# A change to a kernel

A Trainium2 kernel in raw Bass. Each change is traced through the code before it is run; then its result is given, and at the end why.

## The inputs

From the reference program:

~~~python
kernel_name = 'mk_decoder_postln_d4_seqx_r8_c1f794'
~~~

The reference program's inputs, by name, type and shape:

~~~text
x: float32 [32, 64, 256]
ctx_2048: float32 [32, 64, 256]
L0_attn_Wq: float32 [256, 256]
L0_attn_bq: float32 [256]
L0_attn_Wk: float32 [128, 256]
L0_attn_bk: float32 [128]
L0_attn_Wv: float32 [128, 256]
L0_attn_bv: float32 [128]
L0_attn_Wo: float32 [256, 256]
L0_attn_bo: float32 [256]
L0_attn_rand_matrix: float32 [8, 16]
L0_xattn_w: float32 [256]
L0_xattn_u: float32 [256]
L0_ffn_gate_w: float32 [16, 256]
L0_ffn_w_gate_up: float32 [16, 256, 352]
L0_ffn_w_down: float32 [16, 176, 256]
L0_ffn_shared_gate_up: float32 [256, 704]
L0_ffn_shared_down: float32 [352, 256]
L1_attn_W_qkvz: float32 [256, 12288]
L1_attn_W_ba: float32 [256, 64]
L1_attn_conv_w: float32 [8192, 4]
L1_attn_dt_bias: float32 [32]
L1_attn_A_log: float32 [32]
L1_attn_norm_weight: float32 [128]
L1_attn_W_out: float32 [4096, 256]
L1_xattn_Wq: float32 [256, 256]
L1_xattn_Wk: float32 [256, 256]
L1_xattn_Wv: float32 [256, 256]
L1_ffn_w1: float32 [1024, 256]
L1_ffn_b1: float32 [1024]
L1_ffn_w2: float32 [256, 1024]
L1_ffn_b2: float32 [256]
L2_attn_Wq: float32 [256, 1024]
L2_attn_Wk: float32 [256, 1024]
L2_attn_Wv: float32 [256, 2048]
L2_attn_Wg: float32 [256, 2048]
L2_attn_Ws: float32 [256, 1024]
L2_attn_Wo: float32 [2048, 256]
L2_attn_g_norm_weight: float32 [128]
L2_xattn_decay: float32 []
L2_xattn_W_in: float32 [256, 256]
L2_xattn_b_in: float32 [256]
L2_xattn_W_out: float32 [256, 256]
L2_xattn_b_out: float32 [256]
L2_xattn_gamma: float32 [256]
L2_xattn_beta: float32 [256]
L2_ffn_gate_w: float32 [64, 256]
L2_ffn_gu_w: float32 [64, 128, 256]
L2_ffn_dp_w: float32 [64, 256, 64]
L2_ffn_sh_gate_w: float32 [64, 256]
L2_ffn_sh_up_w: float32 [64, 256]
L2_ffn_sh_down_w: float32 [256, 64]
L2_ffn_sh_gate1_w: float32 [1, 256]
L3_attn_Wq: float32 [256, 256]
L3_attn_bq: float32 [256]
L3_attn_Wk: float32 [256, 256]
L3_attn_bk: float32 [256]
L3_attn_Wv: float32 [256, 256]
L3_attn_bv: float32 [256]
L3_attn_Wo: float32 [256, 256]
L3_attn_bo: float32 [256]
L3_ffn_W_router: float32 [256, 8]
L3_ffn_We_gate: float32 [8, 256, 176]
L3_ffn_We_up: float32 [8, 256, 176]
L3_ffn_We_down: float32 [8, 176, 256]
L3_ffn_Ws_gate: float32 [256, 352]
L3_ffn_Ws_up: float32 [256, 352]
L3_ffn_Ws_down: float32 [352, 256]
~~~

## The kernel

This version passes the check below. Parts that the changes do not touch are left out, as marked.

~~~python
from contextlib import ExitStack
import numpy as np
import concourse.bass as bass
from concourse import mybir
P = 128
SEQ = 64
BATCH = 32
D = 256
NTOK = BATCH * SEQ
TILES = NTOK // P
KC = D // P
BLK = 512
NBLK = NTOK // BLK
TPB = BLK // P
LN_EPS = 1e-5
F32, I32 = mybir.dt.float32, mybir.dt.int32
ALU = mybir.AluOpType
ACT = mybir.ActivationFunctionType
AX = mybir.AxisListType
# ... lines 20 to 22 left out
WIDTH = {"f0": 176, "f2": 64, "f3": 176}
# ... lines 24 to 43 left out
    def sb(self, name, shape, kind=F32):
        return self.ctx.enter_context(self.nc.sbuf_tensor(f"{self.name}_{name}", list(shape), kind))
    def ps(self, name, shape):
        return self.ctx.enter_context(self.nc.psum_tensor(f"{self.name}_{name}", list(shape), F32))
    def sem(self, name):
        self.sems.append(self.sem_ctx.enter_context(self.nc.semaphore(f"{self.name}_{name}")))
        return self.sems[-1]
class Count:
    def __init__(self, eng, sem, per=0, turn=0):
        self.eng, self.sem, self.per, self.turn, self.n = eng, sem, per, turn, 0
# ... lines 54 to 65 left out
def rows(ap, n):
    p, m = ap.shape
    return ap.rearrange("p (o m) -> p o m", o=1).to_broadcast([p, n, m])
# ... lines 69 to 81 left out
    def __init__(self, st, u=""):
# ... lines 83 to 86 left out
def normalise(dve, step, N, g, signal):
# ... lines 88 to 98 left out
    for t in range(TPB):
        ins = dve.tensor_scalar(N.s[:, t, :], N.s[:, t, :], N.mean[:, t:t + 1], N.rstd[:, t:t + 1],
# ... lines 101 to 108 left out
def residual_norm(nc, G, tag, out=None):
    W = TPB
    with Stage(nc, f"ln{tag}") as st:
# ... lines 112 to 115 left out
        dve_step, var_ready, std_ready, scaled, normed, last_normed, turned, last_turned, stored = G.norm_sems
        out_stored = G.out_stored
# ... lines 118 to 120 left out
        each, tile_base, last_base, turn_base, last_turn = G.roots, G.tiles_normed, G.norms * W, G.groups_turned, G.norms
        nth = lambda g: each + groups.index(g) + 1
        of = lambda g: slice(g * W, (g + 1) * W)
        with nc.Block() as block:
# ... lines 125 to 174 left out
            def _(act):
# ... lines 176 to 178 left out
                def normalise(g):
                    act.wait_ge(scaled, nth(g))
                    for t in range(g * W, (g + 1) * W):
                        act.activation(G.x_tok[:, t, :], G.x_tok[:, t, :], ACT.Identity,
                                       bias=shift[:, t:t + 1], scale=rstd[:, t:t + 1]).then_inc(normed, 1)
                def keep(g):
# ... lines 185 to 188 left out
                    act.copy(G.xT[:, 0, g * BLK:(g + 1) * BLK], pT[g][:, 0, :]).then_inc(stored, 1)
# ... lines 190 to 204 left out
            if out is None:
                @block.tensor
                def _(pe):
                    def turn(g, signal):
                        for t in range(W):
                            if g == LAST:
                                pe.wait_ge(last_normed, last_base + t + 1)
                            else:
                                pe.wait_ge(normed, tile_base + g * W + t + 1)
# ... lines 214 to 227 left out
            else:
                @block.sync
                def _(sp):
                    for g in (0, 1, LAST, 2) if whole else groups:
# ... lines 232 to 235 left out
                        else:
                            sp.wait_ge(normed, tile_base + (g + 1) * W)
                        sp.dma_start(out[:, of(g), :], G.x_tok[:, of(g), :]).then_inc(out_stored, 16)
                    sp.wait_ge(out_stored, len(groups) * 16)
# ... lines 240 to 267 left out
        self.E, self.top = E, top
        self.logits, self.combine = st.sb("logits", [P, TILES, width]), st.sb("combine", [P, TILES, E + 1])
# ... lines 270 to 272 left out
def mark_best(dve, step, R, value, first_gate=None):
    for t in range(TILES):
        last = dve.max(R.best[:, t, :], value[:, t, 0:R.E])
# ... lines 276 to 281 left out
        last = dve.match_replace(R.left[:, t, :], R.best[:, t, :], value[:, t, 0:R.E], -3.0e38)
# ... lines 283 to 291 left out
def route_groups(dve, step, R, groups, first_gate):
    NG, KEEP, SCALE = 4, 2, 16.0
    best, cmp, tie, rank, keep, before = groups
# ... lines 295 to 297 left out
    mine = best[:, :, :].rearrange("p t (e o) -> p t e o", o=1).to_broadcast(full)
# ... lines 299 to 314 left out
def route_wide(dve, step, R, first_gate):
    E = R.E
# ... lines 317 to 325 left out
def gated_experts(nc, G, tag, d, out=None):
    W, WO = d[f"{tag}_in_w"], d[f"{tag}_out_w"]
    FT = W.shape[0]
    E = EXPERTS[tag]
# ... lines 330 to 333 left out
    N = NBLK * FT
    comb = nc.dram_tensor(f"{tag}_comb", (E1, NTOK), F32, kind="Internal").ap()
    with Stage(nc, tag, G.owed) as st:
        R = Route(st, E, TOP, EW)
# ... lines 338 to 342 left out
        ring = lambda name, shape, deep: [st.sb(f"{name}{u}", shape) for u in range(deep)]
# ... lines 344 to 346 left out
        py = [st.ps(f"py{u}", [P, TPB, D]) for u in range(2)]
# ... lines 348 to 365 left out
        var_ready, std_ready, scaled, normed, turned_x, kept_low, kept_high, out_sent = (
            st.sem(m) for m in ("var_ready", "std_ready", "scaled", "normed", "turned_x", "kept_low", "kept_high", "out_sent"))
        tiles = lambda b: range(b * TPB, (b + 1) * TPB)
# ... lines 369 to 373 left out
        with nc.Block() as block:
            @block.sync
            def _(sp):
# ... lines 377 to 405 left out
                sp.dma_start(comb[:, BLK:NTOK], combT[:, BLK:NTOK]).then_inc(comb_rest, 16)
                for i in range(LAG, N + LAG):
# ... lines 408 to 416 left out
                    if out is not None and b is not None:
                        sp.wait_ge(normed, b + 1)
                        sp.dma_start(out[:, b * TPB:(b + 1) * TPB, :], G.x_tok[:, b * TPB:(b + 1) * TPB, :]).then_inc(out_sent, 16)
                if out is not None:
                    sp.wait_ge(out_sent, (NBLK - 1) * 16)
            @block.tensor
            def _(pe):
# ... lines 424 to 467 left out
                def turn_group(b):
                    pe.wait_ge(normed, b + 1)
# ... lines 470 to 487 left out
            def _(act):
                act.wait_ge(R.shifted, 1)
                act.activation(R.prob[:, :, :], R.prob[:, :, :], ACT.Exp).then_inc(R.exped, 1)
                if tag == "f2":
                    act.activation(R.combine[:, :, E:E1], R.logits[:, :, E:E1], ACT.Sigmoid).then_inc(routed, 1)
                for i in range(N):
# ... lines 494 to 501 left out
                    if b is not None:
# ... lines 503 to 506 left out
                        last.then_inc(normed, 1)
                    b = ended(i, 8)
                    if out is None and b is not None:
                        act.wait_ge(turned_x, b + 1)
                        act.copy(G.xT[:, 0, b * BLK:(b + 1) * BLK], py[b % 2][:, 0:2, :].rearrange("p t e -> p (t e)")).then_inc(kept_low, 1)
            @block.vector
            def _(dve):
# ... lines 514 to 529 left out
                def scales(b):
                    dve.wait_ge(std_ready, b + 1)
                    if b:
                        dve.wait_ge(normed, b)
# ... lines 534 to 567 left out
                for i in range(LAG, N + LAG):
# ... lines 569 to 572 left out
                    if ended(i, 1) is not None:
                        add_y(i // FT - 1)
                    if ended(i, 2) is not None:
                        spread(i // FT - 1)
                    if ended(i, 4) is not None:
                        scales(i // FT - 1)
                    b = ended(i, 8)
                    if out is None and b is not None:
# ... lines 581 to 583 left out
                add_y(NBLK - 1)
ROUTED = {"f0": (4, 2), "f3": (2, 2)}
# ... lines 586 to 594 stand in the diff
    NB, F = most_blocks(tag), WIDTH[tag]
    FH, FR = F // 2, d[f"{tag}_down"].shape[1]
# ... lines 597 to 604 stand in the diff
        gate = st.sb("gate", [P, KC, EW])
        if tag == "f0":
# ... lines 607 to 609 left out
        ring = lambda name, shape, deep: [st.sb(f"{name}{u}", shape) for u in range(deep)]
        lower, ones, mask = st.sb("lower", [P, P]), st.sb("ones", [P, P]), st.sb("mask", [P, E, TILES])
        upto, key = st.sb("upto", [P, E, TILES]), st.sb("key", [P, TILES, E])
        past, first, n_blocks, n_past = (st.sb(m, [P, E]) for m in ("past", "first", "n_blocks", "n_past"))
        over, steps, number = st.sb("over", [P, E, TILES]), st.sb("steps", [P, TILES]), st.sb("number", [P, 1])
# ... lines 615 to 627 stand in the diff
        pl = [bank(b, TPB * EW) for b in range(NBLK)]
        p_before, p_count = bank(4, TILES * E), bank(6, TILES * E)
        pg, pu = [bank(0), bank(1)], [bank(2), bank(3)]
        py = [wide(4).rearrange("p (t e) -> p t e", t=TPB), wide(6).rearrange("p (t e) -> p t e", t=TPB)]
# ... lines 632 to 634 left out
        pyb = [bank(u, D) for u in (6, 7)]
        (gate_here, consts_here, shared_here, dve_step, scored, logits_kept, chosen_made, ranked, keyed, indexed, owners_made,
         owners_kept, masked, up_made, silu_done, hid_done, down_made, y_taken) = (
# ... lines 638 to 649 stand in the diff
            st.sem(m) for m in ("var_ready", "std_ready", "scaled", "normed", "turned_x", "kept_low", "kept_high", "out_sent"))
        tiles = lambda b: range(b * TPB, (b + 1) * TPB)
        of = lambda b: slice(b * TPB, (b + 1) * TPB)
        is_block = lambda i: 0 <= i < NB
        EARLY = NBLK - 1
        with nc.Block() as block:
            @block.sync
            def _(sp):
                def fetch_w(i):
                    u = i % WD
                    if i >= WD:
                        sp.wait_ge(y_made, i - WD + 1)
                    e = sp.value_load(owner_row[0:1, i:i + 1], min_val=0, max_val=E - 1)
                    sp.dma_start(w_gu[u][:, :, :], W_GU[bass.ds(e, 1), :, :, :].rearrange("o p k f -> p (o k) f")).then_inc(w_here[u], 16)
                    sp.dma_start(w_d[u][:, :, :], W_D[bass.ds(e, 1), :, :, :].rearrange("o p k f -> p (o k) f")).then_inc(w_here[u], 16)
# ... lines 665 to 679 stand in the diff
                    sp.dma_start(s_in[j][:, :, :], S_IN[j]).then_inc(shared_here, 16)
                    sp.dma_start(s_out[j][:, :], S_OUT[j]).then_inc(shared_here, 16)
                sp.wait_ge(owners_made, 1)
                sp.dma_start(owner_row.rearrange("o p -> p o"), owner_int[:, :]).then_inc(owners_kept, 16)
# ... lines 684 to 701 stand in the diff
            def _(pool):
                pool.memset(ones[:, :], 1.0)
# ... lines 704 to 724 stand in the diff
                    pe.wait_ge(gate_here, 16)
                    for b in range(NBLK):
                        for t in tiles(b):
# ... lines 728 to 762 left out
                def turn_x(i):
                    if i < 2:
                        pe.wait_ge(hid_done, NS)
                    else:
                        pe.wait_ge(xT_kept, i - 1)
                    pe.wait_ge(x_here[i % XD], (i // XD + 1) * 16)
                    for k in range(KC):
                        last = pe.transpose(pT[i % 2][:, k, :], xb[i % XD][:, k * P:(k + 1) * P], G.ident[:, :])
                    last.then_inc(x_turned, 1)
                def gate_up(i):
                    pe.wait_ge(w_here[i % WD], (i // WD + 1) * 32)
# ... lines 774 to 788 left out
                def project(i):
                    pe.wait_ge(hT_kept, i + 1)
                    if i >= 2:
                        pe.wait_ge(y_kept, i - 1)
# ... lines 793 to 795 left out
                def turn_group(b):
                    pe.wait_ge(normed, b + 1)
                    if b == 0:
                        pe.wait_ge(y_kept, NB)
# ... lines 800 to 823 left out
                for b in range(EARLY if out is None else 0):
                    turn_group(b)
            @block.scalar
            def _(act):
                act.wait_ge(R.shifted, 1)
                act.activation(R.prob[:, :, :], R.prob[:, :, :], ACT.Exp).then_inc(R.exped, 1)
                def take_y(b):
                    act.wait_ge(down_made, (b + 1) * FT)
                    act.copy(G.y[:, of(b), :], py[b % 2][:, :, :]).then_inc(y_taken, 1)
                def keep_xT(i):
                    act.wait_ge(x_turned, i + 1)
# ... lines 835 to 848 stand in the diff
                    act.wait_ge(gu_made, s + 1)
                    if s >= 2:
# ... lines 851 to 854 left out
                for b in range(EARLY):
# ... lines 856 to 858 left out
                    for k, t in enumerate(tiles(b)):
                        last = act.activation(G.x_tok[:, t, :], G.x_tok[:, t, :], ACT.Identity,
                                              bias=shift[:, k:k + 1], scale=rstd[:, k:k + 1])
                    last.then_inc(normed, 1)
                    if out is None:
                        act.wait_ge(turned_x, b + 1)
                        act.copy(G.xT[:, 0, b * BLK:(b + 1) * BLK], bank(2 * b)).then_inc(kept_low, 1)
            @block.vector
            def _(dve):
                step = Count(dve, dve_step)
                def place():
# ... lines 870 to 876 left out
                    total = upto[:, :, TILES - 1:TILES].to_broadcast([P, E, TILES])
                    limits = steps[:, :].rearrange("p (o m) -> p o m", o=1).to_broadcast([P, E, TILES])
                    step(dve.tensor_tensor(over[:, :, :], total, limits, ALU.is_gt))
                    step(dve.tensor_reduce(n_blocks[:, :], over[:, :, :], AX.X, ALU.add))
# ... lines 881 to 883 left out
                    begin = first[:, :].rearrange("p (t e) -> p t e", t=1).to_broadcast([P, TPB, E])
                    for g in range(NBLK):
                        mine = key[:, of(g), :]
                        step(dve.tensor_tensor(mine, upto[:, :, of(g)].rearrange("p e t -> p t e"), begin, ALU.add))
                        step(dve.tensor_tensor(mine, mine, p_before.rearrange("p (t e) -> p t e", e=E)[:, of(g), :], ALU.add))
                        dve.tensor_tensor(mine, mine, R.chosen[:, of(g), :], ALU.mult).then_inc(keyed, 1)
                        dve.wait_ge(keyed, g + 1)
# ... lines 891 to 906 stand in the diff
                    step(last)
                    part = lambda m: group_stats[:, :, m]
# ... lines 909 to 913 left out
                def scales(b):
                    dve.wait_ge(std_ready, b + 1)
                    if b:
                        dve.wait_ge(normed, b)
                    step(dve.reciprocal(rstd[:, :], std[:, :]))
                    dve.scalar_tensor_tensor(shift[:, :], mean2[:, :], -0.5, rstd[:, :], ALU.mult, ALU.mult).then_inc(scaled, 1)
                def shared_hidden(i):
                    dve.wait_ge(silu_done, i + 1)
                    if i >= 2:
                        dve.wait_ge(down_made, i - 1)
# ... lines 924 to 929 stand in the diff
                    dve.wait_ge(g_done, i + 1)
                    if i >= 2:
                        dve.wait_ge(h_turned, i - 1)
                    dve.tensor_tensor(hid[i % 2][:, :], act_g[i % 2][:, :], pgu[i % 2][:, F:2 * F], ALU.mult).then_inc(hidden, 1)
# ... lines 934 to 954 stand in the diff
                    dve.tensor_copy(R.logits[:, of(b), :], pl[b].rearrange("p (t e) -> p t e", e=EW)).then_inc(logits_kept, 1)
                dve.wait_ge(logits_kept, NBLK)
# ... lines 957 to 961 left out
                dve.sem_inc(chosen_made, 1)
                place()
# ... lines 964 to 971 stand in the diff
                    if is_block(s):
                        hide(s)
# ... lines 974 to 977 left out
                for b in range(NBLK):
                    for t in tiles(b):
                        combine(t)
                    dve.wait_ge(combined, (b + 1) * TPB)
                    if b < EARLY:
                        spread(b)
                        scales(b)
# ... lines 985 to 992 stand in the diff
def random_feature_attention(nc, G, tag, d):
# ... lines 994 to 1001 left out
    with Stage(nc, tag, G.owed) as st:
# ... lines 1003 to 1006 left out
        ring = lambda name, shape: [st.sb(f"{name}{u}", shape) for u in range(2)]
        rot = [ring(f"rot{j}", [P, BLK]) for j in range(2)]
        xr, sq = ring("xr", [P, NC3, BLK]), ring("sq", [P, NC3, BLK])
# ... lines 1010 to 1028 left out
        slots = [(t, t // TPB, t % TPB) for t in range(TILES + 3)]
        with nc.Block() as block:
            @block.sync
            def _(sp):
# ... lines 1033 to 1035 left out
                sp.dma_start(w[:, :, :], d["a0_w"]).then_inc(z["w_here"], 16)
# ... lines 1037 to 1046 left out
                sp.dma_start(G.x_tok[:, :, :], d["x_tok"]).then_inc(z["x_here"], 16)
# ... lines 1048 to 1088 left out
            def _(act):
# ... lines 1090 to 1113 left out
                for t, b, i in slots:
                    if 2 <= t < TILES + 2:
                        act.wait_ge(z["o_turned"], t - 1)
                        act.copy(oT[:, :, :], pOT.rearrange("p (c m) -> p c m", c=KC)).then_inc(z["ot_kept"], 1)
# ... lines 1118 to 1124 left out
            def _(dve):
# ... lines 1126 to 1162 left out
                def heads(t):
# ... lines 1164 to 1175 left out
                    dve.tensor_reduce(o[t % 2][:, :], prod[:, :, :], AX.X, ALU.add).then_inc(z["o_ready"], 1)
                def add_y(t):
                    dve.wait_ge(z["y_made"], t + 1)
                    dve.tensor_tensor(G.x_tok[:, t, :], G.x_tok[:, t, :], pY, ALU.add).then_inc(z["y_taken"], 1)
# ... lines 1180 to 1189 left out
                dve.wait_ge(z["x_here"], 16)
# ... lines 1191 to 1202 left out
            def _(pe):
# ... lines 1204 to 1235 left out
                def tail(t):
# ... lines 1237 to 1246 left out
                pe.wait_ge(z["w_here"], 16)
# ... lines 1248 to 1267 left out
def wkv(nc, G, tag, d):
# ... lines 1269 to 1271 left out
    with Stage(nc, tag, G.owed) as st:
# ... lines 1273 to 1279 left out
        py = [st.ps(f"py{g}", [P, TPB, D]) for g in range(NBLK)]
# ... lines 1281 to 1288 left out
        with nc.Block() as block:
            @block.sync
            def _(sp):
# ... lines 1292 to 1298 stand in the diff
                    pool.memset(pad(k1[c]), NEG)
                for t in (a2, e2):
# ... lines 1301 to 1317 left out
            def _(act):
                for c in range(KC):
                    act.copy(cur(k1[c]), k3(c)).then_inc(z["k_ready"], 1)
# ... lines 1321 to 1388 left out
            def _(pe):
                for c in range(KC):
                    for h in range(2):
                        pe.wait_ge(z["made"], 2 * c + h + 1)
                        for t in range(h * HT, (h + 1) * HT):
                            ins = pe.transpose(py[t // TPB][:, t % TPB, c * P:(c + 1) * P], yT[:, c, t * P:(t + 1) * P], G.ident[:, :])
                            if t % TPB == TPB - 1:
                                ins.then_inc(z["turned"], 1)
# ... lines 1397 to 1408 left out
def ternary_ffn(nc, G, tag, d):
    FT = FF // P
    T = G.ternary
    with Stage(nc, tag, G.owed) as st:
# ... lines 1413 to 1423 left out
        py = [st.ps(f"py{u}", [P, TPB, D]) for u in range(2)]
# ... lines 1425 to 1429 left out
        with nc.Block() as block:
# ... lines 1431 to 1450 left out
            def _(dve):
# ... lines 1452 to 1457 left out
                def mean_context():
# ... lines 1459 to 1467 left out
                    dve.tensor_reduce(mean_ctx[:, :, :], c3, AX.X, ALU.add).then_inc(z["averaged"], 1)
# ... lines 1469 to 1547 left out
def ema_summary(nc, G, tag, d):
    W = TPB
    with Stage(nc, tag, G.owed) as st:
# ... lines 1551 to 1556 left out
        of = lambda g: slice(g * W, (g + 1) * W)
        s = G.y
        with nc.Block() as block:
            @block.sync
            def _(sp):
                sp.dma_start(of_seq[:, :], d["of_seq"]).then_inc(z["of_here"], 16)
                sp.dma_start(beta[:, :], d["x2_beta"].to_broadcast([P, D])).then_inc(z["g_here"], 16)
                sp.dma_start(gamma[:, :], d["x2_gamma"].to_broadcast([P, D])).then_inc(z["g_here"], 16)
# ... lines 1565 to 1573 left out
            def _(pool):
                pool.wait_ge(z["g_here"], 32)
                for g in range(NBLK):
                    pool.wait_ge(z["added"], g + 1)
                    x = G.x_tok[:, of(g), :]
                    pool.tensor_tensor(x, x, rows(beta[:, :], W), ALU.add).then_inc(z["with_beta"], 1)
            @block.scalar
            def _(act):
# ... lines 1582 to 1586 left out
                for g in range(NBLK):
# ... lines 1588 to 1590 left out
                    last.then_inc(z["normed"], 1)
# ... lines 1592 to 1594 left out
            def _(dve):
                step = Count(dve, z["step"])
                def statistics(g):
                    dve.wait_ge(z["spread"], g + 1)
                    dve.tensor_tensor(s[:, of(g), :], G.x_tok[:, of(g), :], ps[g][:, :, :], ALU.add).then_inc(z["added"], 1)
# ... lines 1600 to 1614 left out
                def finish(g):
                    dve.wait_ge(z["normed"], g + 1)
                    dve.wait_ge(z["g_here"], 32)
                    dve.tensor_tensor(s[:, of(g), :], s[:, of(g), :], rows(gamma[:, :], W), ALU.mult).then_inc(z["with_gamma"], 1)
# ... lines 1619 to 1657 left out
    of = np.arange(P) % HD
# ... lines 1659 to 1674 left out
def rms_heads_attention(nc, G, tag, d):
    H, HD, EPS, GR, MINE = 32, 8, 1e-6, 4, 4
    WIDE = HD + 1
    SIDES = [(j, c) for j in range(2) for c in range(KC)]
    NS = len(SIDES)
    EARLY = TPB
    with Stage(nc, tag, G.owed) as st:
# ... lines 1682 to 1685 left out
        ring = lambda name, shape: [st.sb(f"{name}{u}", shape) for u in range(2)]
# ... lines 1687 to 1698 left out
        swapped = [st.sem(f"swapped{t}") for t in range(EARLY, TILES)]
        first_swapped = st.sem("first_swapped")
        late_v = lambda t: pO[t % 2][:, 1, D:2 * D]
        tok, of = lambda t: slice(t * P, (t + 1) * P), lambda b: slice(b * BLK, (b + 1) * BLK)
# ... lines 1703 to 1705 left out
        with nc.Block() as block:
            @block.sync
            def _(sp):
# ... lines 1709 to 1716 left out
                sp.wait_ge(z["v_kept"], EARLY)
                for r in range(2):
                    sp.dma_start(v_swap[half[r], 0:EARLY, :, :], v[half[1 - r], 0:EARLY, :, :]).then_inc(first_swapped, 16)
                G.ternary.fetch(sp, d)
                for t in range(EARLY, TILES):
                    sp.wait_ge(z["v_kept"], t + 1)
                    for r in range(2):
                        sp.dma_start(v_swap[half[r], t, :, :], v[half[1 - r], t, :, :]).then_inc(swapped[t - EARLY], 16)
            @block.gpsimd
            def _(pool):
                pool.memset(v[:, :, :, HD:WIDE], 1.0).then_inc(z["ones_set"], 1)
                pool.wait_ge(z["m_here"], 48)
                def spread(t):
                    pool.wait_ge(z["normed"], NS * (t // TPB + 1))
# ... lines 1731 to 1736 left out
                for t in range(TILES):
# ... lines 1738 to 1740 left out
                    pool.tensor_tensor(G.x_tok[:, t, :], G.x_tok[:, t, :], o[t % 2][:, :], ALU.add).then_inc(z["y_added"], 1)
            @block.scalar
            def _(act):
                for b in range(NBLK):
# ... lines 1745 to 1751 left out
                    if b >= 2:
                        act.wait_ge(z["expanded"], (b - 1) * NS)
# ... lines 1754 to 1762 left out
            def _(dve):
                def keep(b, i):
                    dve.wait_ge(z["squared"], b * NS + i + 1)
                    dve.tensor_copy(dst(i, b), pp[i]).then_inc(z["kept"], 1)
                def keep_v(t):
                    dve.wait_ge(z["v_made"], t + 1)
                    dve.tensor_copy(v[:, t, :, 0:HD], (pV[t % 2] if t < EARLY else late_v(t)).rearrange("p (h e) -> p h e", e=HD)).then_inc(z["v_kept"], 1)
# ... lines 1770 to 1776 left out
                        dve.tensor_tensor(dst(i, b), dst(i, b), pE[i % 2], ALU.mult).then_inc(z["normed"], 1)
# ... lines 1778 to 1783 left out
                def divide(t):
# ... lines 1785 to 1791 left out
                    for par in range(2):
                        mine = o[t % 2][:, :].rearrange("p (c r q m e) -> p q r c m e", c=KC, r=2, q=2, m=MINE)[:, par]
# ... lines 1794 to 1826 left out
            def _(pe):
# ... lines 1828 to 1884 left out
                def attend(t):
# ... lines 1886 to 1892 left out
                    for a in range(2):
                        for cm in range(KC * MINE):
                            at = a * 8 + cm
                            for s in range(2):
                                for par in range(2):
                                    r, key = 2 * a + par, s if par == 0 else 1 - s
# ... lines 1899 to 1921 left out
def causal_attention(nc, G, tag, d):
# ... lines 1923 to 1928 left out
    with Stage(nc, tag, G.owed) as st:
# ... lines 1930 to 1934 left out
        ring = lambda name, shape: [st.sb(f"{name}{u}", shape) for u in range(2)]
        rot = [ring(f"rot{j}", [P, BLK]) for j in range(4)]
        v, v_swap = st.sb("v", [P, TILES, H, WIDE]), st.sb("v_swap", [P, TILES, H, WIDE])
        kx, S, E, mx, o = (ring(m, s) for m, s in (("kx", [P, KC, QUART, P]), ("S", [P, H, SEQ]), ("E", [P, H, SEQ]),
                                                   ("mx", [P, H]), ("o", [P, D])))
# ... lines 1940 to 1954 left out
        with nc.Block() as block:
# ... lines 1956 to 2003 left out
            def _(dve):
# ... lines 2005 to 2032 left out
                def divide(t):
# ... lines 2034 to 2040 left out
                    for par in range(2):
                        mine = o[t % 2][:, :].rearrange("p (c r m q e) -> p q r c m e", c=KC, r=2, m=2, q=2)[:, par]
# ... lines 2043 to 2718 left out
def gated_delta(nc, G, tag, d):
# ... lines 2720 to 2728 left out
    with Stage(nc, tag, G.owed) as st:
# ... lines 2730 to 2733 left out
        x_blocks, xt_blocks = (nc.dram_tensor(m, (P, HALF, HALF), F32, kind="Internal").ap() for m in ("x_blocks", "xt_blocks"))
# ... lines 2735 to 2742 left out
        gap, E = st.sb("gap", [P, PROBS, SEQ]), st.sb("E", [P, PROBS, SEQ])
# ... lines 2744 to 2746 left out
        N, A = st.sb("N", [P, SLOTS, PROBS, SEQ]), st.sb("A", [P, SLOTS, PROBS, SEQ])
# ... lines 2748 to 2785 left out
        with nc.Block() as block:
# ... lines 2787 to 2899 left out
            def _(act):
# ... lines 2901 to 2909 left out
                def keep_m(n):
                    act.wait_ge(z["m_made"], n + 1)
                    act.copy(M[:, :, :], v3(wide[:, 0:BLK], SEQ)).then_inc(z["m_kept"], 1)
# ... lines 2913 to 2915 left out
                def keep_yb(n):
                    act.wait_ge(z["yb_made"], n + 1)
                    act.copy(Yb[:, :, :], v3(eb[:, 0:PROBS * HALF], HALF)).then_inc(z["yb_kept"], 1)
# ... lines 2919 to 2936 left out
                def silu_conv(n):
# ... lines 2938 to 2940 left out
                    if n:
                        act.wait_ge(z["normed"], n)
# ... lines 2943 to 2997 left out
            def _(dve):
# ... lines 2999 to 3012 left out
                def take_norms(n):
                    dve.wait_ge(z["normed"], n + 1)
# ... lines 3015 to 3037 left out
                def scaled_decays(n):
# ... lines 3039 to 3046 left out
                    dve.tensor_tensor(kk[:, :, :], b4[:, 1], rows(strict[:, :], TPB), ALU.mult).then_inc(z["kq_kept"], 1)
# ... lines 3048 to 3166 left out
            def _(pe):
                def project(n, j):
                    u = (n // NBLK) % 2
                    if j == 0:
                        pe.wait_ge(z[f"w_here{u}"], (n // NBLK // 2 + 1) * 16)
# ... lines 3172 to 3188 left out
                def norm_sums(n):
# ... lines 3190 to 3196 left out
                    last.then_inc(z["normed"], 1)
# ... lines 3198 to 3207 left out
                def merge_left(n):
                    pe.wait_ge(z[f"x_here{n % NBLK}"], (n // NBLK + 1) * 96)
# ... lines 3210 to 3349 left out
def delta_layouts(a, i):
# ... lines 3351 to 3362 left out
    a["a1_gain"] = i["L1_attn_norm_weight"].reshape(P, 1)
    r, c = np.arange(P)[:, None] % SEQ, np.arange(SEQ)[None, :]
    f = lambda m: m.astype(np.float32)
    a["upto64"], a["strict64"], a["same64"] = f(r <= c), f(r < c), f(r == c)
    a["incl64_scaled"] = f(r <= c) * np.float32(P ** -0.5)
# ... lines 3368 to 3371 left out
def decoder(nc, d, out):
    G = Globals()
    with Stage(nc, "g") as st:
        G.x_tok, G.y = st.sb("x_tok", [P, TILES, D]), st.sb("y", [P, TILES, D])
        G.xT = st.sb("xT", [P, KC, NTOK])
        G.ident, G.zero = st.sb("ident", [P, P]), st.sb("zero", [P, BLK])
        G.summary = st.sb("summary", [BATCH, D])
# ... lines 3379 to 3395 stand in the diff
                    routed_experts(nc, G, tag, d, out if tag == STAGES[-1] else None)
                elif tag in EXPERTS:
# ... lines 3398 to 3409 left out
def feature_major(w):
    return np.ascontiguousarray(np.transpose(w.reshape(w.shape[0], -1, P), (2, 1, 0)))
def in_rows(w):
    return np.ascontiguousarray(np.transpose(w.reshape(-1, P, w.shape[1]), (1, 0, 2)))
def pad_cols(w, n):
    return np.concatenate([w, np.zeros((w.shape[0], n - w.shape[1]), w.dtype)], axis=1)
def pack_experts(gate, up, down):
    F = gate.shape[1]
    FT = -(-F // P)
    parts = []
    for w in (gate, up):
        w = pad_cols(w, FT * P).reshape(KC, P, FT, P)
        parts.append(np.transpose(w, (2, 1, 0, 3)))
    down = np.concatenate([down, np.zeros((FT * P - F, D), down.dtype)], axis=0).reshape(FT, P, D)
# ... lines 3424 to 3429 stand in the diff
    to = np.zeros((E, -(-FH // 16) * 16, 2, D), np.float32)
    to[:, :FH] = np.transpose(down.reshape(E, 2, FH, D), (0, 2, 1, 3))
    a[f"{tag}_down"] = to
    a[f"{tag}_shared_in"], a[f"{tag}_shared_out"] = pack_experts(*shared)
def layouts(i):
    a = {}
    x = i["x"].reshape(TILES, P, D)
    a["x_tok"] = np.ascontiguousarray(np.transpose(x, (1, 0, 2)))
    a["xT"] = feature_major(i["x"].reshape(NTOK, D))
    a["ctxT"] = feature_major(i["ctx_2048"].reshape(NTOK, D))
    a["ident"] = np.eye(P, dtype=np.float32)
    a["zero"] = np.zeros((P, BLK), np.float32)
    a["before4"] = np.ascontiguousarray(np.broadcast_to(np.tri(4, k=-1, dtype=np.float32), (P, 4, 4)))
# ... lines 3443 to 3448 stand in the diff
    pack_routed(a, "f0", gu[:, :, :I], gu[:, :, I:], i["L0_ffn_w_down"], (sh[:, :2 * I], sh[:, 2 * I:], i["L0_ffn_shared_down"]))
    a["f0_gate"] = feature_major(i["L0_ffn_gate_w"])
    gu = np.transpose(i["L2_ffn_gu_w"], (2, 0, 1))
    a["f2_in_w"], a["f2_out_w"] = pack_experts(
        np.concatenate([gu[:, :, :64].reshape(D, -1), i["L2_ffn_sh_gate_w"].T], axis=1),
        np.concatenate([gu[:, :, 64:].reshape(D, -1), i["L2_ffn_sh_up_w"].T], axis=1),
        np.concatenate([np.transpose(i["L2_ffn_dp_w"], (0, 2, 1)).reshape(-1, D), i["L2_ffn_sh_down_w"].T], axis=0))
# ... lines 3456 to 3464 left out
def kernel(**inputs):
# ... lines 3466 to 3473 left out
    got = r.results[0]["out"]
    return np.ascontiguousarray(np.transpose(got, (1, 0, 2))).reshape(BATCH, SEQ, D)
~~~

## The check

Each version is built for the chip and then run in the instruction-level simulator with its race detector on. The run must end, and the outputs must be finite and agree with the reference within bounds. A version can fail by a data race, a semaphore race, a deadlock, NaN or inf, wrong values, a read of memory that it has not written, or a refusal by the build. The simulator fills memory that was never written with NaN and refuses most reads of bytes that still belong to an earlier tile.

## Change 1, to the kernel above

~~~diff
--- before.py
+++ after.py
@@ -586,9 +586,14 @@
 def most_blocks(tag):
     E, top = EXPERTS[tag], ROUTED[tag][0]
     return (NTOK * top + E * (P - 1)) // P
-def clear_slots(sp, G):
-    n = G.slots.shape[0] // P
-    sp.dma_start(G.slots.rearrange("(p n) f -> p n f", p=P), rows(G.zero[:, 0:D], n)).then_inc(G.slots_clear, 16)
+ROW = D + 2
+SPARE = NTOK * 8
+def clear_slots(sp, G, d):
+    sp.dma_start(G.blank[:, :], d["blank"]).then_inc(G.blank_here, 16)
+    sp.wait_ge(G.blank_here, 16)
+    for tag in ROUTED:
+        slots = G.slots[tag]
+        sp.dma_start(slots.rearrange("(n p) f -> p n f", p=P), rows(G.blank[:, :], slots.shape[0] // P)).then_inc(G.slots_clear[tag], 16)
 def routed_experts(nc, G, tag, d, out=None):
     E, EW = EXPERTS[tag], d[f"{tag}_gate"].shape[2]
     K = ROUTED[tag][0]
@@ -597,8 +602,8 @@
     W_GU, W_D, S_IN, S_OUT = (d[f"{tag}_{m}"] for m in ("gate_up", "down", "shared_in", "shared_out"))
     FT = S_IN.shape[0]
     NS = NBLK * FT
-    XD, WD, YD, GD, XTD = 10, 8, 4, len(G.got_here), 3
-    slots, results = G.slots[0:NB * P, :], G.results[0:NB * P, :]
+    XD, WD, YD, GD, XTD, RD = 14, 8, len(G.y_sent), 4, 3, len(G.sent)
+    slots, results = G.slots[tag], G.results
     owner_row = nc.dram_tensor(f"{tag}_owners", (1, P), I32, kind="Internal").ap()
     with Stage(nc, tag, G.owed) as st:
         R = Route(st, E, K, EW)
@@ -615,13 +620,15 @@
         spots = st.sb("spots", [P, TILES, 8])
         index = st.sb("index", [P, TILES, K], I32)
         owner, owner_int = st.sb("owner", [P, 1]), st.sb("owner_int", [P, 1], I32)
-        share, hit = st.sb("share", [P, TILES, K]), st.sb("hit", [P, TILES, E])
+        tail, hit = st.sb("tail", [P, TILES, K, 2]), st.sb("hit", [P, TPB, E])
+        row = [st.sb(f"row{u}", [P, K, ROW]) for u in range(RD)]
         s_in, s_out = ring("s_in", [P, 4, P], FT), ring("s_out", [P, D], FT)
         s_act, s_hid = ring("s_act", [P, BLK], 2), ring("s_hid", [P, BLK], 2)
-        xb, xbT = ring("xb", [P, D], XD), ring("xbT", [P, KC, P], XTD)
+        xb, xbT = ring("xb", [P, ROW], XD), ring("xbT", [P, KC, P], XTD)
         w_gu, w_d = ring("w_gu", [P, KC, 2 * F], WD), ring("w_d", [FR, 2, D], WD)
         act_g, hid, hidT = ring("act_g", [P, F], 2), ring("hid", [P, F], 2), ring("hidT", [FH, 2, P], 2)
         yb, got = ring("yb", [P, D], YD), ring("got", [P, K, D], GD)
+        target = [st.sb(f"target{u}", [P, 1], I32) for u in range(YD)]
         pb = st.ps("pb", [P, 8, BLK])
         bank = lambda n, w=BLK: pb[:, n, 0:w]
         wide = lambda n: pb[:, n:n + 2, :].rearrange("p b m -> p (b m)")
@@ -638,12 +645,14 @@
             st.sem(m) for m in ("gate_here", "consts_here", "shared_here", "step", "scored", "logits_kept", "chosen_made", "ranked",
                                 "keyed", "indexed", "owners_made", "owners_kept", "masked", "up_made", "silu_done", "hid_done",
                                 "down_made", "y_taken"))
+        tail_here, copied, filled = (st.sem(m) for m in ("tail_here", "copied", "filled"))
         (x_turned, xT_kept, gu_made, g_done, hidden, h_turned, hT_kept, y_made, y_kept, combined) = (
             st.sem(m) for m in ("x_turned", "xT_kept", "gu_made", "g_done", "hidden", "h_turned", "hT_kept", "y_made", "y_kept",
                                 "combined"))
-        x_here, w_here, y_sent = ([st.sem(f"{m}{u}") for u in range(deep)] for m, deep in (("x_here", XD), ("w_here", WD), ("y_sent", YD)))
-        sent, got_here = G.sent, G.got_here
-        all_sent, got_base = G.n_sent + TILES * K * 16, list(G.n_got)
+        x_here, w_here, got_here = ([st.sem(f"{m}{u}") for u in range(deep)] for m, deep in (("x_here", XD), ("w_here", WD), ("got_here", GD)))
+        sent, y_sent = G.sent, G.y_sent
+        sent_by = lambda t: G.n_sent[t % RD] + (t // RD + 1) * K * 16
+        y_sent_by = lambda i: G.n_y_sent[i % YD] + (i // YD + 1) * 16
         group_stats, eps = st.sb("group_stats", [P, TPB, 6]), st.sb("eps", [P, 1])
         mean2, gap, var, std, rstd, shift = (st.sb(m, [P, TPB]) for m in ("mean2", "gap", "var", "std", "rstd", "shift"))
         var_ready, std_ready, scaled, normed, turned_x, kept_low, kept_high, out_sent = (
@@ -665,15 +674,21 @@
                 def fetch_x(i):
                     u = i % XD
                     if i >= XD:
-                        sp.wait_ge(x_turned, i - XD + 1)
+                        sp.wait_ge(y_kept, i - XD + 1)
                     sp.dma_start(xb[u][:, :], slots[i * P:(i + 1) * P, :]).then_inc(x_here[u], 16)
-                def store_y(i):
-                    sp.wait_ge(y_kept, i + 1)
-                    sp.dma_start(results[i * P:(i + 1) * P, :], yb[i % YD][:, :]).then_inc(y_sent[i % YD], 16)
+                def fetch_results(t):
+                    if t >= GD:
+                        sp.wait_ge(combined, t - GD + 1)
+                    sp.dma_start(got[t % GD][:, :, :].rearrange("p k f -> p (k f)"),
+                                 results[t * P * K:(t + 1) * P * K, :].rearrange("(p k) f -> p (k f)", k=K)).then_inc(got_here[t % GD], 16)
+                def store_x(b):
+                    sp.wait_ge(normed, b + 1)
+                    sp.dma_start(out[:, of(b), :], G.x_tok[:, of(b), :]).then_inc(out_sent, 16)
                 sp.dma_start(gate[:, :, :], d[f"{tag}_gate"]).then_inc(gate_here, 16)
                 if tag == "f0":
                     sp.dma_start(groups[5][:, :, :], d["before4"]).then_inc(consts_here, 16)
                 sp.dma_start(lower[:, :], d["not_before"]).then_inc(consts_here, 16)
+                sp.dma_start(tail[:, :, :, 0], d[f"{tag}_targets"]).then_inc(tail_here, 16)
                 sp.dma_start(steps[:, :], d["steps128"]).then_inc(consts_here, 16)
                 sp.dma_start(number[:, :], d["number"]).then_inc(consts_here, 16)
                 for j in range(FT):
@@ -684,18 +699,25 @@
                 sp.wait_ge(owners_kept, 16)
                 for i in range(WD):
                     fetch_w(i)
-                sp.wait_ge(sent, all_sent)
+                for t in range(TILES - RD, TILES):
+                    sp.wait_ge(sent[t % RD], sent_by(t))
                 for i in range(XD):
                     fetch_x(i)
                 for i in range(NB):
-                    store_y(i)
                     if i + XD < NB:
                         fetch_x(i + XD)
                     if i + WD < NB:
                         fetch_w(i + WD)
-                for b in range(EARLY if out is not None else 0):
-                    sp.wait_ge(normed, b + 1)
-                    sp.dma_start(out[:, of(b), :], G.x_tok[:, of(b), :]).then_inc(out_sent, 16)
+                for i in range(NB - YD, NB):
+                    sp.wait_ge(y_sent[i % YD], y_sent_by(i))
+                for t in range(GD):
+                    fetch_results(t)
+                for b in range(NBLK):
+                    for t in tiles(b):
+                        if t + GD < TILES:
+                            fetch_results(t + GD)
+                    if out is not None and b < EARLY:
+                        store_x(b)
                 if out is not None:
                     sp.wait_ge(out_sent, EARLY * 16)
             @block.gpsimd
@@ -704,21 +726,17 @@
                 pool.memset(mask[:, :, :], 1.0).then_inc(masked, 1)
                 pool.wait_ge(masked, 1)
                 pool.memset(mask[:, :, 0:1], 0.0).then_inc(masked, 1)
-                pool.wait_ge(G.slots_clear, 16)
-                for g in range(NBLK):
-                    pool.wait_ge(indexed, g + 1)
-                    for t in tiles(g):
-                        for k in range(K):
-                            pool.indirect_dma_start(slots, bass.IndirectOffsetOnAxis(index[:, t, k:k + 1], 0), G.x_tok[:, t, :], None
-                                                    ).then_inc(sent, 16)
-                for u in range(YD):
-                    pool.wait_ge(y_sent[u], 16 * len(range(u, NB, YD)))
+                pool.wait_ge(G.slots_clear[tag], 16)
                 for t in range(TILES):
-                    if t >= GD:
-                        pool.wait_ge(combined, t - GD + 1)
+                    pool.wait_ge(indexed, t // TPB + 1)
+                    pool.wait_ge(filled, t + 1)
                     for k in range(K):
-                        pool.indirect_dma_start(got[t % GD][:, k, :], None, results, bass.IndirectOffsetOnAxis(index[:, t, k:k + 1], 0)
-                                                ).then_inc(got_here[t % GD], 16)
+                        pool.indirect_dma_start(slots, bass.IndirectOffsetOnAxis(index[:, t, k:k + 1], 0), row[t % RD][:, k, :], None
+                                                ).then_inc(sent[t % RD], 16)
+                for i in range(NB):
+                    pool.wait_ge(y_kept, i + 1)
+                    pool.indirect_dma_start(results, bass.IndirectOffsetOnAxis(target[i % YD][:, 0:1], 0), yb[i % YD][:, :], None
+                                            ).then_inc(y_sent[i % YD], 16)
             @block.tensor
             def _(pe):
                 def score():
@@ -835,14 +853,35 @@
                     if i >= XTD:
                         act.wait_ge(gu_made, i - XTD + 1)
                     act.copy(xbT[i % XTD][:, :, :], pT[i % 2]).then_inc(xT_kept, 1)
-                for i in range(NS):
+                def copy_x(t):
+                    if t >= RD:
+                        act.wait_ge(sent[t % RD], sent_by(t - RD))
+                    act.copy(row[t % RD][:, :, 0:D], rows(G.x_tok[:, t, :], K)).then_inc(copied, 1)
+                def fill(t):
+                    act.wait_ge(indexed, t // TPB + 1)
+                    act.copy(row[t % RD][:, :, D:ROW], tail[:, t, :, :]).then_inc(filled, 1)
+                def shared_silu(i):
                     act.wait_ge(up_made, i + 1)
                     if i >= 2:
                         act.wait_ge(hid_done, i - 1)
                     act.activation(s_act[i % 2][:, :], pg[i % 2], ACT.Silu).then_inc(silu_done, 1)
+                for t in range(RD):
+                    copy_x(t)
+                shared_silu(0)
+                shared_silu(1)
+                for t in range(RD):
+                    fill(t)
+                for i in range(2, NS):
+                    shared_silu(i)
                     if i >= FT and i % FT == 1:
                         take_y(i // FT - 1)
+                    if i + 2 < TILES:
+                        copy_x(i + 2)
+                        fill(i + 2)
                 take_y(NBLK - 1)
+                for t in range(NS + 2, TILES):
+                    copy_x(t)
+                    fill(t)
                 keep_xT(0)
                 keep_xT(1)
                 for s in range(NB):
@@ -891,16 +930,23 @@
                         for t in tiles(g):
                             last = dve.max(spots[:, t, :], key[:, t, :])
                         step(last)
-                        dve.tensor_scalar(index[:, of(g), :], spots[:, of(g), 0:K], -1.0, None, ALU.add).then_inc(indexed, 1)
+                        step(dve.tensor_scalar(index[:, of(g), :], spots[:, of(g), 0:K], -1.0, None, ALU.add))
+                        if g == 0:
+                            dve.wait_ge(tail_here, 16)
+                        find_shares(g).then_inc(indexed, 1)
                 def name_owners():
                     step(dve.tensor_scalar(past[:, :], n_past[:, :], number[:, 0:1], None, ALU.is_le))
                     step(dve.tensor_reduce(owner[:, :], past[:, :], AX.X, ALU.add))
                     dve.tensor_scalar(owner_int[:, :], owner[:, :], float(E - 1), None, ALU.min).then_inc(owners_made, 1)
-                def find_shares():
+                def find_shares(g):
+                    mine, shares = key[:, of(g), :], R.combine[:, of(g), 0:E]
                     for k in range(K):
-                        step(dve.tensor_tensor(hit[:, :, :], key[:, :, :], spots[:, :, k:k + 1].to_broadcast([P, TILES, E]), ALU.is_equal))
-                        step(dve.tensor_tensor(hit[:, :, :], hit[:, :, :], R.combine[:, :, 0:E], ALU.mult))
-                        step(dve.tensor_reduce(share[:, :, k:k + 1].rearrange("p t o -> p (t o)"), hit[:, :, :], AX.X, ALU.add))
+                        step(dve.tensor_tensor(hit[:, :, :], mine, spots[:, of(g), k:k + 1].to_broadcast([P, TPB, E]), ALU.is_equal))
+                        step(dve.tensor_tensor(hit[:, :, :], hit[:, :, :], shares, ALU.mult))
+                        last = dve.tensor_reduce(tail[:, of(g), k, 1], hit[:, :, :], AX.X, ALU.add)
+                        if k < K - 1:
+                            step(last)
+                    return last
                 def spread(b):
                     for k, t in enumerate(tiles(b)):
                         last = dve.bn_stats(group_stats[:, k, :], G.x_tok[:, t, :])
@@ -924,6 +970,7 @@
                     dve.tensor_tensor(s_hid[i % 2][:, :], s_act[i % 2][:, :], pu[i % 2], ALU.mult).then_inc(hid_done, 1)
                 def add_shared(b):
                     dve.wait_ge(y_taken, b + 1)
+                    dve.wait_ge(copied, (b + 1) * TPB)
                     x = G.x_tok[:, of(b), :]
                     step(dve.tensor_tensor(x, x, G.y[:, of(b), :], ALU.add))
                 def hide(i):
@@ -934,21 +981,21 @@
                 def keep_y(i):
                     dve.wait_ge(y_made, i + 1)
                     if i >= YD:
-                        dve.wait_ge(y_sent[i % YD], (i // YD) * 16)
-                    dve.tensor_copy(yb[i % YD][:, :], pyb[i % 2]).then_inc(y_kept, 1)
+                        dve.wait_ge(y_sent[i % YD], y_sent_by(i - YD))
+                    dve.tensor_copy(target[i % YD][:, :], xb[i % XD][:, D:D + 1])
+                    dve.tensor_scalar(yb[i % YD][:, :], pyb[i % 2], xb[i % XD][:, D + 1:ROW], None, ALU.mult).then_inc(y_kept, 1)
                 def keep_hT(i):
                     dve.wait_ge(h_turned, i + 1)
                     if i >= 2:
                         dve.wait_ge(y_made, i - 1)
                     dve.tensor_copy(hidT[i % 2][:, :, :], phT[i % 2][0:FH, :, :]).then_inc(hT_kept, 1)
                 def combine(t):
-                    dve.wait_ge(got_here[t % GD], got_base[t % GD] + (t // GD + 1) * K * 16)
-                    x = G.x_tok[:, t, :]
-                    for k in range(K):
-                        ins = dve.scalar_tensor_tensor(x, got[t % GD][:, k, :], share[:, t, k:k + 1], x, ALU.mult, ALU.add)
-                        if k < K - 1:
-                            step(ins)
-                    ins.then_inc(combined, 1)
+                    dve.wait_ge(got_here[t % GD], (t // GD + 1) * 16)
+                    x, n, some = G.x_tok[:, t, :], K, got[t % GD]
+                    while n > 1:
+                        n //= 2
+                        step(dve.tensor_tensor(some[:, 0:n, :], some[:, 0:n, :], some[:, n:2 * n, :], ALU.add))
+                    dve.tensor_tensor(x, x, some[:, 0, :], ALU.add).then_inc(combined, 1)
                 step(dve.memset(eps[:, :], LN_EPS))
                 for b in range(NBLK):
                     dve.wait_ge(scored, b + 1)
@@ -964,8 +1011,6 @@
                 name_owners()
                 for i in range(NS):
                     shared_hidden(i)
-                find_shares()
-                dve.wait_ge(sent, all_sent)
                 for b in range(NBLK):
                     add_shared(b)
                 for s in range(NB + 2):
@@ -985,8 +1030,8 @@
                     if b and out is None:
                         dve.wait_ge(turned_x, b)
                         dve.tensor_copy(G.xT[:, 1, (b - 1) * BLK:b * BLK], bank(2 * b - 1)).then_inc(kept_high, 1)
-    G.n_sent = all_sent
-    G.n_got = [n + len(range(u, TILES, GD)) * K * 16 for u, n in enumerate(got_base)]
+    G.n_sent = [sent_by(TILES - RD + u) for u in range(RD)]
+    G.n_y_sent = [n + len(range(u, NB, YD)) * 16 for u, n in enumerate(G.n_y_sent)]
 def store_y(act, G, py, y_made, y_taken, b):
     act.wait_ge(y_made, b + 1)
     act.copy(G.y[:, dyn(b, TPB), :], py[:, :, :]).then_inc(y_taken, 1)
@@ -1292,7 +1337,7 @@
                 sp.dma_start(wu[:, :, :], d["x0_wu"]).then_inc(z["wu_here"], 16)
                 for c in range(KC):
                     sp.dma_start(vT[:, c, :], d["ctxT"][:, c, :]).then_inc(z[f"v_here{c}"], 16)
-                clear_slots(sp, G)
+                clear_slots(sp, G, d)
             @block.gpsimd
             def _(pool):
                 for c in range(KC):
@@ -3379,17 +3424,22 @@
         G.owed, G.norms, G.norm_steps, G.roots, G.tiles_normed, G.groups_turned = [], 0, 0, 0, 0, 0
         G.norm_sems = [st.sem(m) for m in ("step", "var_ready", "std_ready", "scaled", "normed", "last_normed", "turned", "last_turned",
                                            "stored")]
-        G.out_stored, G.slots_clear = st.sem("out_stored"), st.sem("slots_clear")
-        G.sent, G.got_here, G.n_sent, G.n_got = st.sem("sent"), [st.sem(f"got_here{u}") for u in range(3)], 0, [0] * 3
-        n_slots = P * max(map(most_blocks, ROUTED))
-        G.slots, G.results = (nc.dram_tensor(m, (n_slots, D), F32, kind="Internal").ap() for m in ("slots", "results"))
+        G.out_stored, G.blank_here = st.sem("out_stored"), st.sem("blank_here")
+        G.blank = st.sb("blank", [P, ROW])
+        G.slots, G.slots_clear = {}, {}
+        for tag in ROUTED:
+            G.slots[tag] = nc.dram_tensor(f"{tag}_slots", (P * most_blocks(tag), ROW), F32, kind="Internal").ap()
+            G.slots_clear[tag] = st.sem(f"{tag}_slots_clear")
+        G.results = nc.dram_tensor("results", (SPARE + P, D), F32, kind="Internal").ap()
+        G.sent, G.y_sent = ([st.sem(f"{m}{u}") for u in range(4)] for m in ("sent", "y_sent"))
+        G.n_sent, G.n_y_sent = [0] * 4, [0] * 4
         if "a0" not in STAGES:
             load(nc, [(G.x_tok[:, :, :], d["x_tok"]), (G.xT[:, :, :], d["xT"]), (G.ident[:, :], d["ident"]),
                       (G.zero[:, :], d["zero"])], st.sem("loaded"))
             with nc.Block() as block:
                 @block.sync
                 def _(sp):
-                    clear_slots(sp, G)
+                    clear_slots(sp, G, d)
         for tag in STAGES:
             with ExitStack() as early:
                 if tag in ROUTED:
@@ -3424,6 +3474,8 @@
     return np.ascontiguousarray(np.concatenate(parts, axis=2)), np.ascontiguousarray(down)
 def pack_routed(a, tag, gate, up, down, shared):
     E, F = gate.shape[0], gate.shape[2]
+    K = ROUTED[tag][0]
+    a[f"{tag}_targets"] = np.ascontiguousarray(np.transpose(np.arange(NTOK * K, dtype=np.float32).reshape(TILES, P, K), (1, 0, 2)))
     both = np.concatenate([gate, up], axis=2).reshape(E, KC, P, 2 * F)
     a[f"{tag}_gate_up"] = np.ascontiguousarray(np.transpose(both, (0, 2, 1, 3)))
     FH = F // 2
@@ -3443,6 +3495,8 @@
     p, m = np.arange(P)[:, None], np.arange(P)[None, :]
     a["not_before"] = -(p >= m).astype(np.float32)
     a["steps128"] = np.ascontiguousarray(np.broadcast_to(np.arange(TILES, dtype=np.float32) * P, (P, TILES)))
+    a["blank"] = np.zeros((P, ROW), np.float32)
+    a["blank"][:, D] = SPARE + np.arange(P)
     a["number"] = np.arange(P, dtype=np.float32).reshape(P, 1)
     I = 176
     gu, sh = i["L0_ffn_w_gate_up"], i["L0_ffn_shared_gate_up"]
~~~

### Trace

1. The diff, hunk by hunk.
   - `clear_slots`: loads `G.blank` [128, 258], then one DMA per tag into `G.slots[tag]`, incrementing `slots_clear[tag]`.
   - Constants: XD=14, WD=8, YD=4, GD=4, XTD=3, RD=4.
   - Buffers: `tail` replaces `share`; `hit` shrinks; `row`×4 and `target`×4 are new; `xb` rows become 258 wide.
   - Semaphores: `tail_here`, `copied`, `filled`, four `got_here`; `sent` and `y_sent` become global lists with bases.
   - SP: `fetch_x` waits on `y_kept`; `store_y` is gone; `fetch_results`, `store_x` and a load of `tail[:, :, :, 0]` are new.
   - Pool: scatters `row` to `slots` and `yb` to `results`; the gathers are gone.
   - ACT: `copy_x` and `fill`.
   - DVE: `find_shares(g)` moves inside `place`; `keep_y` scales and copies the target; `combine` becomes a tree; `add_shared` waits on `copied`.
   - `decoder` and layouts: new DRAM tensors, bases, `targets` and `blank`.

2. Clearing. `rows(G.blank[:, :], n)` is [128, n, 258], and the destination `"(n p) f -> p n f"` has the same shape. SP waits `blank_here` 16 first. Each `slots_clear[tag]` receives one DMA of 16, and Pool waits for 16. With f0's K=4 and E=16, NB is 79, so about 79·128/16 = 632 descriptors per engine, far below 65,535. Every column of every slot row is written: x is 0, share is 0, and the target is 16384+p. No unwritten read arises here.

3. `tail`. SP writes column 0 with +16 on `tail_here`; DVE waits for it at g == 0 and then writes column 1. ACT reads both after `indexed`. Does ACT see the DMA? `find_shares(0).then_inc(indexed, 1)` follows DVE's wait, so the order is transitive. `act.wait_ge(indexed, t // TPB + 1)` is 1 for t=0 and 4 for t=15. DVE's later writes touch other tiles. The 4-byte destination runs are slow but legal: at most 128·16·4/16 = 512 data descriptors per engine.

4. `find_shares(g)`. `mine` is [P,4,E], the broadcast spots are [P,4,E], and `tail[:, of(g), k, 1]` is [P,4]. Each dependent pair has a `step` except the final reduce, which carries `indexed`. The next group rewrites `hit` only after several stepped DVE instructions. `R.combine` now has to be complete before `place()`; its writers are in left-out lines ahead of `dve.sem_inc(chosen_made, 1)`. Those lines cannot be checked, and no printed line contradicts it.

5. `row` ring. `copy_x(4)` waits `sent_by(0)` = base+64 for K=4, exactly the four DMAs of tile 0. Tile 4's DMAs need `filled` 5, which comes after that wait, so increments of two tiles never mix on one semaphore. `copy_x(15)` waits `sent_by(11)` = base+192. SP waits `sent_by(12..15)` = base+256 on each of the four. `G.n_sent` then becomes base+256, evaluated from the old list. The counts agree.

6. ACT order against deadlock. f0's shared width 352 gives FT=3, NS=12. ACT does `copy_x` 0..3, silu 0 and 1, `fill` 0..3 (needs `indexed` 1), then i=2..11 with tiles 4..13, and finally 14 and 15. Can `fill(0)` block `place`? The printed part of `place` waits on nothing from silu. The PE order of ranking against shared matmuls is left out. `shared_hidden` follows `place` on DVE, so silu 2, which needs `hid_done` 1, can go ahead. `take_y(0)` at i=4 precedes `copy_x(6)`, whose wait depends only on Pool, `indexed` and `filled`. No cycle is visible.

7. `add_shared(b)` writes `x_tok` tiles 4b..4b+3. The removed `sent` wait protected the scatter source, which is now `row`. ACT's copies still read `x_tok`, and `dve.wait_ge(copied, (b + 1) * TPB)` covers them, since ACT is strict FIFO per the Trainium skill's PSUM page. This closes.

8. Expert loop. `fetch_x(14)` waits `y_kept` 1, after DVE has read `xb[0]` columns 256 and 257 and, through `y_made`, after PE's reads. `keep_y(4)` waits `y_sent_by(0)` = base+16 before rewriting `target[0]` and `yb[0]`. Pool waits `y_kept` i+1, carried by the second DVE instruction of the pair, so the earlier target copy is covered by in-order DVE. fp32 to int32 of at most 16511 is exact. `tensor_scalar` takes one PSUM tensor and an SBUF [P,1] pointer scalar; both are legal. No cycle: Pool needs `y_kept` i+1, and DVE needs only the scatter four blocks back.

9. Target arithmetic. The value is t·P·K + p·K + k, and `fetch_results` reads rows t·P·K onward as `"(p k) f -> p (k f)"`, the same layout. All NTOK·K ≤ 8192 rows are written once, below SPARE = 16384. SP waits the last four `y_sent_by`, covering all blocks, before reading. Values are share·y, and the tree for K=4 (n=2, then 1) or K=2 (n=1) is stepped. The routed sum agrees with the old weighted sum up to rounding.

10. `got` ring. `fetch_results(4)` waits `combined` 1; `combine(4)` waits `got_here[0]` 32. One DMA is in flight per semaphore. `store_x(0)` waits `normed` 1, which needs tiles 0..3, already fetched; tiles 4..7 have been issued by then. Last fetch: tile 15 waits `combined` 12. No deadlock.

11. Spare rows. Within one scatter, blank slots have targets SPARE+p, unique because p is the slot's partition, so the duplicate-index warning of the Trainium skill's DMA page is met. Across scatters? A blank at row p of block i and of block i+1 both write `results[SPARE+p]`, and up to four scatters are in flight. NB is a worst case, so the final blocks are often entirely blank. The same DMA page says two DMAs on one queue are not ordered, so this write-after-write is not ordered on hardware. The bytes are zeros from both, and no instruction reads rows from SPARE on, so values are unaffected. The remaining question is whether the detector resolves data-dependent rows between scatters of one Pool queue; the Trainium skill does not say. The old code left many scatters to `slots` in flight together, but on disjoint rows, so it does not settle this. The point stays open.

12. Space and reuse. `row` adds about 16.1 KiB, `xb` about 4.1 KiB, and `got` 4 KiB for K=4; `blank` adds 1 KiB, and `hit` shrinks. Printed large buffers come to roughly 165 KiB, with routing buffers left out, so the total cannot be formed. `results` is reused by f3 only after f0's `combine` has waited for every read.

13. Weighing. Ring counts, index layout and waits all close. The riskiest new access is the scatter to the spare rows: unordered, with equal zero data that is never read. If the detector followed row addresses, it would be a data race. The SBUF total and the left-out routing lines are lesser doubts. `sp.wait_ge(y_sent[i % YD], y_sent_by(i))` closes every result row that is actually read. The likeliest outcome is a pass, with a data race as the main alternative.

Verdict before the run: it passes the check (chance of passing: 62 in 100).

### Result

The version was refused by the build.

~~~text
ValueError: Your last dimension for f0_tail ap.ap=[[128, 128], [2, 64]] isn't contiguous! This results in O(n) DMAs for 1 element each. Fix or silence with `dma_start(..., allow_slow_non_contiguous=True)` or `with nc.allow_non_contiguous_dma(reason=...)`, which add [1, 1] padding
  line 3526, in kernel: decoder(nc, d, out)
  line 3446, in decoder: routed_experts(nc, G, tag, d, out if tag == STAGES[-1] else None)
  line 665, in routed_experts: @block.sync
  line 691, in _: sp.dma_start(tail[:, :, :, 0], d[f"{tag}_targets"]).then_inc(tail_here, 16)
~~~

## Trying a fix

The build refuses the destination of the `tail_here` load. `tail` is `[P, TILES, K, 2]`; for f0, K = 4, so one partition holds 16·4·2 = 128 elements. `tail[:, :, :, 0]` takes every second one: 64 elements at step 2, the message's `[[128, 128], [2, 64]]`. Step 3 of the trace judged these runs slow but legal, yet `dma_start` rejects a last dimension that is not contiguous. The new load line, with the pair innermost in `tail`, set it off. A repair has to give the targets one contiguous run per partition, without the override. Moving the pair dimension ahead of `TILES` does so and needs no further buffer or semaphore; `fill` and `find_shares` must follow the new order. No other printed DMA added by the change has a strided last dimension.

~~~diff
--- before.py
+++ after.py
@@ -621,5 +621,5 @@
         index = st.sb("index", [P, TILES, K], I32)
         owner, owner_int = st.sb("owner", [P, 1]), st.sb("owner_int", [P, 1], I32)
-        tail, hit = st.sb("tail", [P, TILES, K, 2]), st.sb("hit", [P, TPB, E])
+        tail, hit = st.sb("tail", [P, 2, TILES, K]), st.sb("hit", [P, TPB, E])
         row = [st.sb(f"row{u}", [P, K, ROW]) for u in range(RD)]
         s_in, s_out = ring("s_in", [P, 4, P], FT), ring("s_out", [P, D], FT)
@@ -689,5 +689,5 @@
                     sp.dma_start(groups[5][:, :, :], d["before4"]).then_inc(consts_here, 16)
                 sp.dma_start(lower[:, :], d["not_before"]).then_inc(consts_here, 16)
-                sp.dma_start(tail[:, :, :, 0], d[f"{tag}_targets"]).then_inc(tail_here, 16)
+                sp.dma_start(tail[:, 0, :, :], d[f"{tag}_targets"]).then_inc(tail_here, 16)
                 sp.dma_start(steps[:, :], d["steps128"]).then_inc(consts_here, 16)
                 sp.dma_start(number[:, :], d["number"]).then_inc(consts_here, 16)
@@ -860,5 +860,5 @@
                 def fill(t):
                     act.wait_ge(indexed, t // TPB + 1)
-                    act.copy(row[t % RD][:, :, D:ROW], tail[:, t, :, :]).then_inc(filled, 1)
+                    act.copy(row[t % RD][:, :, D:ROW], tail[:, :, t, :].rearrange("p c k -> p k c")).then_inc(filled, 1)
                 def shared_silu(i):
                     act.wait_ge(up_made, i + 1)
@@ -944,5 +944,5 @@
                         step(dve.tensor_tensor(hit[:, :, :], mine, spots[:, of(g), k:k + 1].to_broadcast([P, TPB, E]), ALU.is_equal))
                         step(dve.tensor_tensor(hit[:, :, :], hit[:, :, :], shares, ALU.mult))
-                        last = dve.tensor_reduce(tail[:, of(g), k, 1], hit[:, :, :], AX.X, ALU.add)
+                        last = dve.tensor_reduce(tail[:, 1, of(g), k], hit[:, :, :], AX.X, ALU.add)
                         if k < K - 1:
                             step(last)
~~~

The load now writes 64 adjacent elements per partition, from a source of the same order. `fill` still delivers target then share for each k, and `find_shares` still writes four values per k, so values, waits and the size of `tail` stay as they were. The build stopped early, so later faults may be hidden: the SBUF total, left-out routing lines, and above all the unordered scatters of blank slots to the same spare rows of `results`. These outweigh any risk in the patch. Chance of passing: 60 in 100.

The patched version failed with a data race.

~~~text
RaceCondition: Single-core race (core 0)
WRITE(results) without proper synchronization with prior op WRITE(results) that updates g_y_sent2 to 288, but this WRITE only waited on g_y_sent2 >= 272. Both are SDMA packets (numbered per (queue, engine) ring, over the whole run, in the order their producers registered them): prior is packet #134 on SWDGE queue 0 (qPoolDynamic) engine 3; current is packet #135 on SWDGE queue 0 (qPoolDynamic) engine 3: same ring (engine 3), but no packet from #134 up to (not including) #135 carries DMB or WB, and a bit on the later packet itself orders nothing before it. Remedy: DMB or WB on the earlier packe [cut]
[cut]
~~~

### A second try, on top of the first

The first fault is gone: the build and much of the run succeed, and a race it hid now shows, the point step 11 left open. `g_y_sent2` at 288 is its eighteenth increment of 16, from base 0: block 2 + 17·4 = 70 of f0. With f0's 16·4 = 64 `row` scatters ahead, #134 and #135 are likely blocks 70 and 71. The current write knows only 272, block 66, through `keep_y(70)`. Blank slots at one partition p of both blocks carry the target `SPARE + p`, set by the `a["blank"][:, D]` line, so both scatters write that row of `results`; one ring does not order a write after a write. A repair must order every such pair. Pool can wait for its preceding scatter, needing no more memory; separate spare rows per ring slot would also do, but need more layout.

~~~diff
--- before.py
+++ after.py
@@ -736,4 +736,6 @@
                 for i in range(NB):
                     pool.wait_ge(y_kept, i + 1)
+                    if i:
+                        pool.wait_ge(y_sent[(i - 1) % YD], y_sent_by(i - 1))
                     pool.indirect_dma_start(results, bass.IndirectOffsetOnAxis(target[i % YD][:, 0:1], 0), yb[i % YD][:, :], None
                                             ).then_inc(y_sent[i % YD], 16)
~~~

Before scatter i, Pool now waits for the full 16 of scatter i - 1, so all writes to `results` within a tag form one chain, whichever ring carries them. The wait depends only on a DMA already issued, so it adds no deadlock; the counts and bases stay. Only one result scatter is in flight, which gives up some overlap. The part after block 71, with `fetch_results`, `combine` and f3, has not been exercised and is the remaining risk. Chance of passing: 83 in 100.

The patched version passed the check.

The first patch's own run got past the build; this run shows that the second patch, on top of it, removes the race. Nothing was run on a chip. The wait cures the race but adds more order than needed: it also chains scatters whose targets are all distinct. "A repair must order every such pair" is too strong: separate spare rows per ring slot need no added wait, since `keep_y(i)` already waits for scatter i - YD. The first try's "has to" is too strong as well: the message also offers an explicit override, and it asks only for a contiguous last dimension, not for one run per partition. Matching packets to blocks 70 and 71 assumes one packet per scatter on that ring and no earlier Pool DMAs in left-out lines.

## Why change 1 failed

The message itself shows that the build refuses a strided last dimension without explicit permission. The Trainium skill's DMA page gives the reason: such a dimension lowers to one descriptor per element. Before the change no such line existed: `share` was filled by DVE alone, with no DMA.

Second rule: within one ring a write after an earlier write is not ordered, even when both carry the same bytes. Before the change `store_y` wrote disjoint rows of `results`, so no two of its writes within a tag met.

On a chip. The build refuses this version, so no program exists and nothing reaches a chip.

The trace in hindsight. Step 3 went wrong: "The 4-byte destination runs are slow but legal: at most 128·16·4/16 = 512 data descriptors per engine." The count is right, and the pattern was seen. "Legal" was assumed: the step gave only a descriptor count and did not consider a build check on the last dimension. The DMA page's row on a strided last dimension was the warning.

Step 13 therefore ranked a data race on the spare rows as the main alternative and never named a build refusal of this DMA. Its "waits all close" was wrong as well: no wait ordered scatters fewer than YD blocks apart that share spare rows. The second run settled step 11's open point: the detector does follow data-dependent rows between scatters, and equal zeros that are never read do not excuse the overlap. The patched version passed, so the space doubt of step 12 is gone too.

To carry over. When a new DMA loads one column of an interleaved tile, write out its access pattern. In raw Bass, a last step above 1 with a count above 1 is refused by this build unless the call or an enclosing `nc.allow_non_contiguous_dma` explicitly allows it. When several scatters are in flight, give their dummy rows separate addresses or order the scatters, even if the data is equal and never read.
